# A change to a kernel

A Trainium2 kernel in raw Bass. Each change is traced through the code before it is run; then its result is given, and at the end why.

## The inputs

The reference program's inputs, by name, type and shape:

~~~text
x: float32 [3327, 256]
adj: int32 [3327, 3327]
L0_gnn_W_self: float32 [256, 256]
L0_gnn_b_self: float32 [256]
L0_gnn_W_nb: float32 [256, 256]
L0_gnn_b_nb: float32 [256]
L0_gnn_W_comb: float32 [512, 256]
L0_gnn_b_comb: float32 [256]
L0_ffn_W_q: float32 [256, 2048]
L0_ffn_keys: float32 [8, 128, 2, 128]
L0_ffn_down_embed: float32 [32768, 256]
L0_ffn_up_embed: float32 [32768, 256]
~~~

## The kernel

This version passes the check below. Parts that the changes do not touch are left out, as marked.

~~~python
from contextlib import ExitStack
import numpy as np
import concourse.bass as bass
from concourse import mybir
from concourse.alu_op_type import AluOpType as ALU
ACT = mybir.ActivationFunctionType
AX = mybir.AxisListType
F32, F16, BF16, I32 = mybir.dt.float32, mybir.dt.float16, mybir.dt.bfloat16, mybir.dt.int32
P = 128
D = 256
# ... lines 11 to 16 stand in the diff
SLOTS = [(i0 + a) * TOPK + b for i0, ni, nj in RECTS for a in range(ni) for b in range(nj)]
S = len(SLOTS)
assert all(i * TOPK + j in SLOTS for i in range(TOPK) for j in range(TOPK) if (i + 1) * (j + 1) <= TOPK)
def graph_and_experts(nc, x, adj_t, wself_t, wnb_t, wcomb, bcols, bcomb, wq_t, keys_t, down_t, up, out):
    N = x.shape[0]
    T = (N + P - 1) // P
    LAST = N - (T - 1) * P
    CA = 20
    PH = 2 * HEADS
    assert T % 2 == 0
    GROUPS = [(T * g // 4, T * (g + 1) // 4) for g in range(4)]
    with ExitStack() as ctx:
        def sb(name, shape, dt=F32):
            return ctx.enter_context(nc.sbuf_tensor(name, shape, dt))
        def psum(name, shape, dt=F32):
            return ctx.enter_context(nc.psum_tensor(name, shape, dt))
        def sem(name):
            return ctx.enter_context(nc.semaphore(name))
        xs = sb("xs", [P, T, D])
# ... lines 36 to 42 stand in the diff
        up_rows = sb("up_rows", [3, P], BF16)
        down_sb = sb("down_sb", [P, KD, S])
        up_sb = sb("up_sb", [S, D])
        ident = sb("ident", [P, P])
        neg_half = sb("neg_half", [P, T])
# ... lines 48 to 56 stand in the diff
        keys_in = x1_flat[:, (KD + PH) * D:(KD + PH) * D + PH * KEYS].rearrange("p (q k) -> p q k", q=PH)
        wc_in = gelu_all[:].rearrange("p t s -> p (t s)")[:, 0:4 * D].rearrange("p (k d) -> p k d", k=4)
        st6 = sb("st6", [P, T, 6])
        mv = sb("mv", [P, T, 2])
        rs0 = sb("rs0", [P, T])
# ... lines 62 to 65 left out
        mask = sb("mask", [P, 2, T, P], F16)
# ... lines 67 to 69 left out
        xs_cur = sb("xs_cur", [P, 2, D])
        x_cur = sb("x_cur", [P, 2, D])
        lhs4 = sb("lhs4", [P, 4, P])
        r1 = sb("r1", [P, D])
        st6b = sb("st6b", [P, 6])
# ... lines 75 to 88 stand in the diff
        taken = sb("taken", [P, HEADS, S])
        rem1 = sb("rem1", [P, HEADS, S])
# ... lines 91 to 100 stand in the diff
        wt = sb("wt", [S, P])
        up_keep = sb("up_keep", [P, D])
        out_sb = sb("out_sb", [P, 2, D])
        agg_ps = [psum(f"agg_ps{b}", [P, 512]) for b in range(2)]
        tp_ps = psum("tp_ps", [P, 4, P])
        ob_bank = psum("ob_bank", [P, 512])
        ob_ps = ob_bank[:, 0:D]
        sim_ps = [psum(f"sim_ps{b}", [P, 4, KEYS]) for b in range(2)]
        tp2_ps = psum("tp2_ps", [P, 512])
        up_ps = psum("up_ps", [P, 512])
        h_ps, wt_ps = tp2_ps[:, D:D + S], up_ps[0:S, D:D + P]
        x_in = [sem(f"x_in{g}") for g in range(len(GROUPS))]
        fold_in, small_in, expert_in = sem("fold_in"), sem("small_in"), sem("expert_in")
        filled, ident_ready, zeroed = sem("filled"), sem("ident_ready"), sem("zeroed")
        stat_steps, stats_x, rstd_x = sem("stat_steps"), sem("stats_x"), sem("rstd_x")
# ... lines 116 to 121 stand in the diff
        agg_done, deg_step, rdeg_ready, aggn_ready = sem("agg_done"), sem("deg_step"), sem("rdeg_ready"), sem("aggn_ready")
        tp_done, lhs_ready, ob_done, r1_ready, x1_ready = (
# ... lines 124 to 129 stand in the diff
        ranked, cand_ready, below_ready, e1_ready, top_ready, drop_ready, e16_ready, taken_ready, z_step, zrec_ready = (
            sem("ranked"), sem("cand_ready"), sem("below_ready"), sem("e1_ready"), sem("top_ready"),
            sem("drop_ready"), sem("e16_ready"), sem("taken_ready"), sem("z_step"), sem("zrec_ready"))
        up_kept = sem("up_kept")
        steps = [sem("steps_even"), sem("steps_odd")]
        pool_step, w_ready, wt_done, wt_ready, up_done, out_ready = (
            sem("pool_step"), sem("w_ready"), sem("wt_done"), sem("wt_ready"), sem("up_done"), sem("out_ready"))
        apart_dve, apart_act, apart_pool, apart_pe = sem("apart_dve"), sem("apart_act"), sem("apart_pool"), sem("apart_pe")
        def wait_apart(eng, s, value, own):
            eng.wait_ge(s, value)
            eng.sem_inc(own, 1)
        def tiles_loop(eng, first, last, offsets, step):
            lo_i = 2 - min(offsets) + (-min(offsets)) % 2
            n2 = (T - 1 - max(offsets) - lo_i + 1) // 2
            for i in range(first, lo_i):
                step(i, i % 2, lambda off, i=i: 0 <= i + off < T)
            with eng.Fori(lo_i // 2, lo_i // 2 + n2) as pair:
                step(pair * 2, 0, lambda off: True)
                step(pair * 2 + 1, 1, lambda off: True)
            for i in range(lo_i + 2 * n2, last + 1):
                step(i, i % 2, lambda off, i=i: 0 <= i + off < T)
        def loads(t, b):
            return 8 * (t - b) + 16
        def at_least(eng, s, value):
            if type(value) is not int or value > 0:
                eng.wait_ge(s, value)
        block = ctx.enter_context(nc.Block())
        @block.sync
        def _(sp):
            def load_x(g):
                t0, t1 = GROUPS[g]
                if t1 < T:
                    sp.dma_start(xs[:, t0:t1, :],
                                 x[t0 * P:t1 * P, :].rearrange("(t p) d -> p t d", p=P)).then_inc(x_in[g], 16)
                    return
                sp.dma_start(xs[:, t0:T - 1, :],
                             x[t0 * P:(T - 1) * P, :].rearrange("(t p) d -> p t d", p=P)).then_inc(x_in[g], 16)
                sp.wait_ge(zeroed, 1)
                sp.dma_start(xs[0:LAST, T - 1, :], x[(T - 1) * P:N, :]).then_inc(x_in[g], 16)
            def load_small():
                sp.dma_start(wc_in, wcomb.rearrange("(c p) d -> p c d", p=P)).then_inc(small_in, 16)
                sp.dma_start(wn_in[:], wnb_t.rearrange("(c p) d -> p c d", p=P)).then_inc(small_in, 16)
                sp.dma_start(ws_in, wself_t.rearrange("(c p) d -> p c d", p=P)).then_inc(small_in, 16)
                sp.dma_start(b_in[:], bcols).then_inc(small_in, 16)
                sp.dma_start(bc_in[:], bcomb).then_inc(small_in, 16)
            def spread_bias():
                sp.wait_ge(cvec_ready, 6)
                sp.dma_start(cbias[:], cpart[:]).then_inc(bias_in, 16)
            def load_raw(t, b):
                at_least(sp, inv_ready, t - 1)
                at_least(sp, mask_rest, t - 1)
                sp.dma_start(raw[:, b], adj_t[bass.ds(t, 1)].rearrange("o p c i -> (o p) c i")).then_inc(raw_loaded[b], 16)
            def load_cur(t, b):
                if type(t) is int and t == 0:
                    sp.wait_ge(xs_ready, T)
                at_least(sp, tp_done, t - 1)
                at_least(sp, x1_ready, t - 1)
                sp.dma_start(xs_cur[:, b], xs[:, bass.ds(t, 1), :].rearrange("p o d -> p (o d)")).then_inc(xs_loaded[b], 16)
                rows = LAST if type(t) is int and t == T - 1 else P
                sp.dma_start(x_cur[0:rows, b], x[bass.ds(t * P, rows), :]).then_inc(x_loaded[b], 16)
            def store(t, b):
                sp.wait_ge(out_ready, t + 1)
                rows = LAST if type(t) is int and t == T - 1 else P
                sp.dma_start(out[bass.ds(t * P, rows), :], out_sb[0:rows, b]).then_inc(stored[b], 16)
            def step(i, b, live):
                if live(5):
                    load_raw(i + 5, 1 - b)
                if live(3) and not (type(i) is int and i == -3):
                    load_cur(i + 3, 1 - b)
                if live(-4):
                    store(i - 4, b)
            load_x(0)
            load_x(1)
            load_small()
# ... lines 204 to 216 stand in the diff
        @block.gpsimd
        def _(pool):
            pool.memset(ident[:], 0.0).then_inc(filled, 1)
            pool.memset(neg_half[:], -0.5).then_inc(filled, 1)
            pool.memset(eps[:], EPS).then_inc(filled, 1)
# ... lines 222 to 228 stand in the diff
                r = slice(*GROUPS[g])
                pool.wait_ge(stats_x, GROUPS[g][1])
                pool.tensor_tensor(rs0[:, r], mv[:, r, 1], eps[:, r], ALU.add).then_inc(rstd_x, 1)
                pool.wait_ge(rstd_x, 2 * g + 1)
                pool.tensor_tensor(rs1[:, r], rs0[:, r], neg_half[:, r], ALU.pow).then_inc(rstd_x, 1)
            def low_of_x(g):
                r = slice(*GROUPS[g])
                pool.wait_ge(hi_ready, g + 1)
                pool.tensor_tensor(lo[:, r], xs[:, r], hi[:, r, 0:D], ALU.subtract).then_inc(lo_ready, 1)
            def pairs(t, b):
                wait_apart(pool, ranked, 4 * t + 4, apart_pool)
                slot = 0
                for i0, ni, nj in RECTS:
                    o = cand[:, b, :, slot:slot + ni * nj].rearrange("p h (i j) -> p h i j", j=nj)
                    sx = s16[:, b, 0, :, i0:i0 + ni].rearrange("p h (i o) -> p h i o", o=1)
                    sy = s16[:, b, 1, :, 0:nj].rearrange("p h (o j) -> p h o j", o=1)
                    last = pool.tensor_tensor(o, sx.to_broadcast([P, HEADS, ni, nj]),
                                              sy.to_broadcast([P, HEADS, ni, nj]), ALU.add)
                    slot += ni * nj
                last.then_inc(cand_ready, 1)
            def fall(t, b):
                at_least(pool, e1_ready, t)
                wait_apart(pool, cand_ready, t + 1, apart_pool)
                pool.tensor_tensor(below[:], cand[:, b], cand[:, b, :, 0:1].to_broadcast([P, HEADS, S]),
                                   ALU.subtract).then_inc(below_ready, 1)
            def fall_top(t):
                at_least(pool, e16_ready, t)
                wait_apart(pool, top_ready, t + 1, apart_pool)
                pool.tensor_tensor(drop[:], top[:], top[:, :, 0:1].to_broadcast([P, HEADS, TOPK]),
                                   ALU.subtract).then_inc(drop_ready, 1)
            def weigh(t):
                def chain(n):
                    wait_apart(pool, pool_step, 5 * t + n, apart_pool)
                pool.wait_ge(e1_ready, t + 1)
                wait_apart(pool, taken_ready, t + 1, apart_pool)
                pool.tensor_tensor(sel[:], e1[:], taken[:], ALU.mult).then_inc(pool_step, 1)
                chain(1)
                wait_apart(pool, zrec_ready, t + 1, apart_pool)
                pool.tensor_tensor(prob[:], sel[:],
                                   zrec[:].rearrange("p (h o) -> p h o", o=1).to_broadcast([P, HEADS, S]),
                                   ALU.mult).then_inc(pool_step, 1)
            def sum_heads(t):
                def chain(n):
                    wait_apart(pool, pool_step, 5 * t + n, apart_pool)
                chain(2)
                pool.tensor_tensor(half4, prob[:, 0:4], prob[:, 4:8], ALU.add).then_inc(pool_step, 1)
                chain(3)
                pool.tensor_tensor(half2, half4[:, 0:2], half4[:, 2:4], ALU.add).then_inc(pool_step, 1)
                chain(4)
                pool.tensor_tensor(coef[:], half2[:, 0], half2[:, 1], ALU.add).then_inc(pool_step, 1)
                chain(5)
            def scale_by_gelu(t, b):
                at_least(pool, wt_done, t)
                wait_apart(pool, gelu_ready, t + 2 - b, apart_pool)
                pool.tensor_tensor(w[:], coef[:], gelu_all[:, bass.ds(t, 1), :].rearrange("p o s -> p (o s)"),
                                   ALU.mult).then_inc(w_ready, 1)
            def residual(t, b):
                wait_apart(pool, r1_ready, t + 1, apart_pool)
                wait_apart(pool, x_loaded[b], loads(t, b), apart_pool)
# ... lines 288 to 297 stand in the diff
                wait_apart(pool, up_kept, t + 1, apart_pool)
                pool.tensor_tensor(out_sb[:, b], up_keep[:], x1[:, bass.ds(t, 1), :].rearrange("p o d -> p (o d)"),
                                   ALU.add).then_inc(out_ready, 1)
            def mask_part(t, b):
                wait_apart(pool, raw_loaded[b], loads(t, b), apart_pool)
                if type(t) is not int or t > 1:
                    wait_apart(pool, agg_done, t - 1, apart_pool)
                pool.tensor_scalar(mask[:, b, CA:T], raw[:, b, CA:T], 1.0, 0.0, ALU.min,
                                   ALU.max).then_inc(mask_rest, 1)
            def step(i, b, live):
                if live(-2):
# ... lines 309 to 329 stand in the diff
            rstd_of_x(2)
# ... lines 331 to 337 stand in the diff
                act.wait_ge(folded, 1)
                act.copy(wab[:, 0:2], tp_ps[:].rearrange("p (a b) k -> p a (b k)", a=2)).then_inc(fold_kept, 1)
                act.wait_ge(folded, 2)
                act.copy(wab[:, 2:4], tp2_ps[:].rearrange("p (a d) -> p a d", a=2)).then_inc(fold_kept, 1)
            def keep_wsim(n):
# ... lines 343 to 348 stand in the diff
                act.copy(hi[:, r, 0:D], xs[:, r]).then_inc(hi_ready, 1)
            def mask_inv(t, b):
                act.wait_ge(raw_loaded[b], loads(t, b))
                at_least(act, mask_act, t)
                act.activation(inv[:], raw[:, b, 0:CA], ACT.Relu, bias=1.0, scale=-1.0).then_inc(inv_ready, 1)
            def mask_of(t, b):
                act.wait_ge(inv_ready, t + 1)
                at_least(act, agg_done, t - 1)
                act.activation(mask[:, b, 0:CA], inv[:], ACT.Relu, bias=1.0, scale=-1.0).then_inc(mask_act, 1)
            def mean(t, b):
                act.wait_ge(rdeg_ready, t + 1)
                act.activation(aggn[:], agg_ps[b][:, 0:D], ACT.Copy, scale=rdeg[:, b:b + 1]).then_inc(aggn_ready, 1)
            def keep_lhs(t):
                act.wait_ge(tp_done, t + 1)
                act.copy(lhs4[:], tp_ps[:]).then_inc(lhs_ready, 1)
            def relu(t):
# ... lines 365 to 382 stand in the diff
            def exp(t):
                act.wait_ge(below_ready, t + 1)
                at_least(act, pool_step, 5 * t - 4)
                act.activation(e1[:], below[:], ACT.Exp).then_inc(e1_ready, 1)
            def exp_top(t):
                act.wait_ge(drop_ready, t + 1)
                at_least(act, z_step, t)
                act.activation(e16[:], drop[:], ACT.Exp).then_inc(e16_ready, 1)
            def mark(t):
                act.wait_ge(top_ready, t + 1)
                at_least(act, pool_step, 5 * t - 4)
                act.activation(taken[:], rem2[:], ACT.Relu, bias=minus_one[:], scale=2.0 / TAKEN).then_inc(taken_ready, 1)
            def keep_up(t):
                act.wait_ge(up_done, t + 1)
                at_least(act, out_ready, t)
                act.copy(up_keep[:], up_ps[:, 0:D]).then_inc(up_kept, 1)
            def keep_wt(t):
# ... lines 400 to 432 stand in the diff
                if live(-2):
                    keep_wt(i - 2)
            high_of_x(0)
            keep_wab()
            high_of_x(1)
            mask_inv(0, 0)
# ... lines 439 to 452 stand in the diff
        @block.vector
        def _(dve):
            dve.memset(xs[:, T - 1, :], 0.0).then_inc(zeroed, 1)
            dve.memset(minus_one[:], -1.0).then_inc(zeroed, 1)
            def mask_part(t):
                dve.wait_ge(raw_loaded[t], 16)
                dve.tensor_scalar(mask[:, t, CA:T], raw[:, t, CA:T], 1.0, 0.0, ALU.min, ALU.max).then_inc(mask_rest, 1)
            def stats_of_x(g):
                t0, t1 = GROUPS[g]
                dve.wait_ge(x_in[g], 32 if t1 == T else 16)
                for t in range(t0, t1):
                    dve.bn_stats(st6[:, t], xs[:, t]).then_inc(stat_steps, 1)
# ... lines 465 to 467 left out
            def normalise_x(g):
                t0, t1 = GROUPS[g]
                dve.wait_ge(rstd_x, 2 * g + 2)
                dve.tensor_scalar(rs2[:, t0:t1], rs1[:, t0:t1], UP, None, ALU.mult).then_inc(scale_x, 1)
                dve.wait_ge(scale_x, g + 1)
                for t in range(t0, t1):
                    dve.tensor_scalar(xs[:, t], xs[:, t], mv[:, t, 0:1], rs2[:, t:t + 1], ALU.subtract,
                                      ALU.mult).then_inc(xs_ready, 1)
            stats_of_x(0)
            stats_of_x(1)
            normalise_x(0)
            stats_of_x(2)
            normalise_x(1)
            stats_of_x(3)
# ... lines 482 to 500 stand in the diff
                dve.wait_ge(deg_step, t + 1)
                dve.reciprocal(rdeg[:, b:b + 1], deg1[:, b:b + 1]).then_inc(rdeg_ready, 1)
            count = [0, 0]
            def signal(ins, b):
                count[b] += 1
                ins.then_inc(steps[b], 1)
                return count[b]
            def rank(t, b, sb_, g):
                wait_apart(dve, sim_ready, 4 * t + g + 1, apart_dve)
                if type(t) is not int or t > 1:
# ... lines 511 to 513 left out
                done = [signal(dve.max(best[k][:, 0:8], sim_sb[:, b, q]), sb_) for k, q in enumerate(rows)]
                for k, q in enumerate(rows):
                    dve.wait_ge(steps[sb_], done[k])
                    done[k] = signal(dve.match_replace(rest[:, k], best[k][:, 0:8], sim_sb[:, b, q], TAKEN), sb_)
# ... lines 518 to 523 left out
            def take(t, b, sb_, h0):
                hs = range(h0, h0 + 4)
                if h0 == 0:
                    wait_apart(dve, cand_ready, t + 1, apart_dve)
                    if type(t) is not int or t > 0:
                        wait_apart(dve, drop_ready, t, apart_dve)
                        wait_apart(dve, taken_ready, t, apart_dve)
                n = {h: signal(dve.max(top[:, h, 0:8], cand[:, b, h]), sb_) for h in hs}
                for h in hs:
                    dve.wait_ge(steps[sb_], n[h])
                    n[h] = signal(dve.match_replace(rem1[:, h], top[:, h, 0:8], cand[:, b, h], TAKEN), sb_)
# ... lines 535 to 544 left out
            def norm(t):
                dve.wait_ge(e16_ready, t + 1)
                dve.tensor_reduce(zsum[:], e16[:], AX.X, ALU.add).then_inc(z_step, 1)
                dve.wait_ge(z_step, t + 1)
                at_least(dve, pool_step, 5 * t - 3)
                dve.reciprocal(zrec[:], zsum[:]).then_inc(zrec_ready, 1)
            def stats(t):
                wait_apart(dve, x1_ready, t + 1, apart_dve)
# ... lines 553 to 588 stand in the diff
            for dst, src, c0 in ((tp_ps[:].rearrange("p (a b) k -> p a (b k)", a=2), wn_in, 2),
                                 (tp2_ps[:].rearrange("p (a d) -> p a d", a=2), ws_in, 0)):
                for m in range(KD):
                    for k in range(KD):
                        mm = pe.matmul(dst[:, m], src[:, k, m * P:(m + 1) * P], wc_in[:, c0 + k], start=(k == 0),
                                       stop=(k == KD - 1))
                mm.then_inc(folded, 1)
            for c in range(4):
                mm = pe.matmul(up_ps[0:1, 0:D], b_in[:, c:c + 1], wc_in[:, c], start=(c == 0), stop=(c == 3))
            mm.then_inc(folded, 1)
            def fold_sim(n):
                if n == 0:
                    pe.wait_ge(fold_in, 32)
                if n > 1:
                    pe.wait_ge(fold_kept, n + 1)
                for a in range(4):
                    q = 4 * (n // 2) + a
                    mm = pe.matmul(sim_ps[n % 2][:, a], wq_in[:, q, (n % 2) * P:(n % 2 + 1) * P], keys_in[:, q],
                                   start=True, stop=True)
                mm.then_inc(folded, 1)
            def aggregate(t, b, c0, c1):
                if c0 == 0:
                    pe.wait_ge(mask_act, t + 1)
                    pe.wait_ge(mask_rest, t + 1)
                    at_least(pe, aggn_ready, t - 1)
                for c in range(c0, c1):
                    if type(t) is int and t == 0:
                        for g in range(len(GROUPS)):
                            if c == GROUPS[g][0]:
                                pe.wait_ge(hi_ready, g + 1)
                                if g < 3:
                                    pe.wait_ge(lo_ready, g + 1)
                                else:
                                    pe.wait_ge(lo_last, 1)
                    if c > 0:
                        pe.matmul(agg_ps[b][:, 0:D], mask[:, b, c], lo[:, c], start=False, stop=False)
                    mm = pe.matmul(agg_ps[b][:, 0:D + 1], mask[:, b, c], hi[:, c, 0:D + 1], start=(c == 0),
                                   stop=(c == T - 1))
                    if c == 0:
                        pe.matmul(agg_ps[b][:, 0:D], mask[:, b, c], lo[:, c], start=False, stop=False)
                return mm
            def turn(t, b):
                pe.wait_ge(aggn_ready, t + 1)
                pe.wait_ge(xs_loaded[b], loads(t, b))
                at_least(pe, lhs_ready, t)
                for k in range(KD):
                    pe.transpose(tp_ps[:, k], aggn[:, k * P:(k + 1) * P], ident[:])
                for k in range(KD):
                    mm = pe.transpose(tp_ps[:, KD + k], xs_cur[:, b, k * P:(k + 1) * P], ident[:])
                mm.then_inc(tp_done, 1)
            def combine(t):
                pe.wait_ge(lhs_ready, t + 1)
                at_least(pe, r1_ready, t)
                pe.matmul(ob_ps, up_rows[:], cbias[:], start=True, stop=False)
                for q in range(4):
                    mm = pe.matmul(ob_ps, lhs4[:, q], wab[:, q], start=False, stop=(q == 3))
                mm.then_inc(ob_done, 1)
            def turn_x2(t):
                pe.wait_ge(x2_ready, t + 1)
                at_least(pe, h_ready, t)
# ... lines 649 to 671 stand in the diff
                pe.wait_ge(wt_ready, t + 1)
# ... lines 673 to 712 stand in the diff
           L0_ffn_W_q, L0_ffn_keys, L0_ffn_down_embed, L0_ffn_up_embed):
    import numpy as _np
    import concourse.bacc as _bacc
    from concourse import mybir as _mybir
    from concourse.bass_utils import run_bass_kernel_spmd as _run
# ... lines 718 to 724 left out
    keys_t = _np.asarray(L0_ffn_keys).transpose(3, 2, 0, 1).reshape(P, 2 * HEADS, KEYS)
# ... lines 726 to 750 left out
~~~

## The check

Each version is built for the chip and then run in the instruction-level simulator with its race detector on. The run must end, and the outputs must be finite and agree with the reference within bounds. A version can fail by a data race, a semaphore race, a deadlock, NaN or inf, wrong values, a read of memory that it has not written, or a refusal by the build. The simulator fills memory that was never written with NaN and refuses most reads of bytes that still belong to an earlier tile. The race detector takes semaphore waits and drains, with what follows from them, as order. Queue order serves between TensorE's matmuls and transposes, except in the row-tile case below; on another engine it does not order a compute instruction's write after an earlier compute instruction's read, whatever the distance. It also counts as data races, when nothing orders them, two engines on one PSUM bank and 32-partition quadrant, reads included; two matmuls from different row tiles of one tiling mode into one bank and quadrant; and two Pool instructions in which different Q7 cores both read or both write the same 16 partitions, the cores being counted from each operand's start partition. A wait on an engine's compute instruction covers its earlier compute instructions. Most reads of SBUF or PSUM bytes last written under another tensor's name are refused, padding included.

## Change 1, to the kernel above

~~~diff
--- before.py
+++ after.py
@@ -11,6 +11,7 @@
 KD = D // P
 HEADS, KEYS, TOPK = 8, 128, 16
 EPS = 1e-5
+TINY = 1e-30
 UP = 2048.0
 TAKEN = -(2.0 ** 127)
 RECTS = [(0, 1, 16), (1, 1, 8), (2, 2, 5), (4, 4, 3), (8, 8, 1)]
@@ -36,7 +37,9 @@
         hi = sb("hi", [P, T, D + 2], F16)
         lo = sb("lo", [P, T, D], F16)
         x1 = sb("x1", [P, T, D])
-        wsim = sb("wsim", [P, KD, PH * KEYS])
+        wsim_hi = sb("wsim_hi", [P, KD, PH * KEYS], F16)
+        wsim_lo = sb("wsim_lo", [P, KD, PH * KEYS], F16)
+        wsim_scale = sb("wsim_scale", [P, 3])
         wab = sb("wab", [P, 4, D])
         cpart = sb("cpart", [1, 3, D], BF16)
         cbias = sb("cbias", [3, D], BF16)
@@ -48,9 +51,7 @@
         eps = sb("eps", [P, T])
         minus_one = sb("minus_one", [P, 1])
         gelu_all = sb("gelu_all", [P, T, S])
-        wn_in = sb("wn_in", [P, KD, D])
         b_in = sb("b_in", [P, 4])
-        bc_in = sb("bc_in", [1, D])
         x1_flat = x1[:].rearrange("p t d -> p (t d)")
         ws_in = x1_flat[:, 0:KD * D].rearrange("p (k d) -> p k d", k=KD)
         wq_in = x1_flat[:, KD * D:(KD + PH) * D].rearrange("p (q d) -> p q d", q=PH)
@@ -75,14 +76,20 @@
         mvb = sb("mvb", [P, 2])
         veps = sb("veps", [P, 1])
         rstd = sb("rstd", [P, 1])
+        shift = sb("shift", [P, 1])
         x2 = sb("x2", [P, D])
         x2t = sb("x2t", [P, KD, P])
+        x2t_hi = sb("x2t_hi", [P, KD, P], F16)
+        x2t_lo = sb("x2t_lo", [P, KD, P], F16)
         sim_sb = sb("sim_sb", [P, 2, PH, KEYS])
-        cvec = sim_sb[0:1, 0, 0:6].rearrange("p (n a) k -> p n (a k)", n=3)
+        sim_flat = sim_sb[:].rearrange("p b q k -> p b (q k)")
+        wn_in = sim_flat[:, 0, 0:KD * D].rearrange("p (k d) -> p k d", k=KD)
+        wsim = sim_flat
         hpair = sb("hpair", [P, 2, S])
         rest = sb("rest", [P, 4, KEYS])
         s16 = sb("s16", [P, 2, 2, HEADS, TOPK])
         cand = sb("cand", [P, 2, HEADS, S])
+        cvec = cand[0:1].rearrange("p b h s -> p (b h s)")[:, 0:3 * D].rearrange("p (n d) -> p n d", n=3)
         top = sb("top", [P, HEADS, TOPK])
         drop = sb("drop", [P, HEADS, TOPK])
         e16 = sb("e16", [P, HEADS, TOPK])
@@ -91,10 +98,15 @@
         rem2 = sb("rem2", [P, HEADS, S])
         below = sb("below", [P, HEADS, S])
         e1 = sb("e1", [P, HEADS, S])
+        bc_in = e1[0:1].rearrange("p h s -> p (h s)")[:, 0:D]
         sel = sb("sel", [P, HEADS, S])
         zsum = sb("zsum", [P, HEADS])
         zrec = sb("zrec", [P, HEADS])
         prob = sb("prob", [P, HEADS, S])
+        ones_row = prob[0:1].rearrange("p h s -> p (h s)")[:, 0:P]
+        max8 = sb("max8", [P, PH // 2])
+        max1 = sb("max1", [P, 1])
+        max0 = sb("max0", [1, 1])
         half4, half2 = sel[:, 0:4], sel[:, 4:6]
         coef = sb("coef", [P, S])
         w = sb("w", [P, S])
@@ -116,6 +128,9 @@
         scale_x, xs_ready, hi_ready, lo_ready = sem("scale_x"), sem("xs_ready"), sem("hi_ready"), sem("lo_ready")
         lo_last = sem("lo_last")
         folded, fold_kept, cvec_ready, bias_in = sem("folded"), sem("fold_kept"), sem("cvec_ready"), sem("bias_in")
+        max_step, max_turned, max_spread, scale_step, hi_split, lo_split = (
+            sem("max_step"), sem("max_turned"), sem("max_spread"), sem("scale_step"), sem("hi_split"),
+            sem("lo_split"))
         raw_loaded, xs_loaded, x_loaded, stored = (
             [sem(f"{n}_{e}") for e in ("even", "odd")] for n in ("raw_loaded", "xs_loaded", "x_loaded", "stored"))
         inv_ready, mask_act, mask_rest = sem("inv_ready"), sem("mask_act"), sem("mask_rest")
@@ -124,6 +139,7 @@
             sem("tp_done"), sem("lhs_ready"), sem("ob_done"), sem("r1_ready"), sem("x1_ready"))
         st_step, mv_ready, veps_step, rstd_ready, x2_ready = (
             sem("st_step"), sem("mv_ready"), sem("veps_step"), sem("rstd_ready"), sem("x2_ready"))
+        x2hi_ready, x2lo_ready = sem("x2hi_ready"), sem("x2lo_ready")
         tp2_done, x2t_ready, sim_done, sim_ready, h_done, h_ready, gelu_ready = (
             sem("tp2_done"), sem("x2t_ready"), sem("sim_done"), sem("sim_ready"), sem("h_done"), sem("h_ready"),
             sem("gelu_ready"))
@@ -204,13 +220,13 @@
             load_x(2)
             load_x(3)
             load_raw(0, 0)
-            load_raw(1, 1)
             sp.dma_start(wq_in, wq_t).then_inc(fold_in, 16)
             sp.dma_start(keys_in, keys_t).then_inc(fold_in, 16)
+            load_cur(0, 0)
+            load_raw(1, 1)
             sp.dma_start(down_sb[:], down_t.rearrange("(c p) s -> p c s", p=P)).then_inc(expert_in, 16)
             sp.dma_start(up_sb[:], up).then_inc(expert_in, 16)
             spread_bias()
-            load_cur(0, 0)
             tiles_loop(sp, -3, T + 3, (-4, 5), step)
             for b in range(2):
                 sp.wait_ge(stored[b], 8 * T)
@@ -222,7 +238,8 @@
             pool.memset(up_rows[:], UP).then_inc(filled, 1)
             pool.memset(hi[:, :, D:D + 2], 1.0).then_inc(filled, 1)
             pool.memset(x_cur[:], 0.0).then_inc(filled, 1)
-            pool.wait_ge(filled, 6)
+            pool.memset(ones_row, 1.0).then_inc(filled, 1)
+            pool.wait_ge(filled, 7)
             pool.affine_select(out=ident[:], in_=ident[:], compare_op=ALU.not_equal, fill=1.0, base=0,
                                pattern=[[-1, P]], channel_multiplier=1).then_inc(ident_ready, 1)
             def rstd_of_x(g):
@@ -288,10 +305,17 @@
                 pool.tensor_tensor(x1[:, bass.ds(t, 1), :].rearrange("p o d -> p (o d)"), r1[:], x_cur[:, b],
                                    ALU.add).then_inc(x1_ready, 1)
             def rstd_of(t):
+                at_least(pool, x2_ready, t)
                 wait_apart(pool, mv_ready, t + 1, apart_pool)
-                pool.tensor_tensor(veps[:], mvb[:, 1:2], eps[:, 0:1], ALU.add).then_inc(veps_step, 1)
-                wait_apart(pool, veps_step, t + 1, apart_pool)
-                pool.tensor_tensor(rstd[:], veps[:], neg_half[:, 0:1], ALU.pow).then_inc(rstd_ready, 1)
+                pool.tensor_scalar(veps[:], mvb[:, 1:2], EPS, UP ** -2, ALU.add, ALU.mult).then_inc(veps_step, 1)
+                wait_apart(pool, veps_step, 2 * t + 1, apart_pool)
+                pool.tensor_tensor(rstd[:], veps[:], neg_half[:, 0:1], ALU.pow).then_inc(veps_step, 1)
+                wait_apart(pool, veps_step, 2 * t + 2, apart_pool)
+                pool.tensor_scalar(shift[:], mvb[:, 0:1], rstd[:], -1.0, ALU.mult, ALU.mult).then_inc(rstd_ready, 1)
+            def low_of_x2t(t):
+                pool.wait_ge(x2hi_ready, t + 1)
+                wait_apart(pool, x2t_ready, t + 1, apart_pool)
+                pool.tensor_tensor(x2t_lo[:], x2t[:], x2t_hi[:], ALU.subtract).then_inc(x2lo_ready, 1)
             def finish(t, b):
                 if type(t) is not int or t > 1:
                     pool.wait_ge(stored[b], loads(t, b) - 16)
@@ -309,21 +333,24 @@
                     fall_top(i - 2)
                 if live(-1):
                     pairs(i - 1, 1 - b)
+                if live(4):
+                    mask_part(i + 4, b)
+                if live(-2):
+                    weigh(i - 2)
                 if live(2):
                     residual(i + 2, b)
                 if live(-2):
-                    weigh(i - 2)
+                    sum_heads(i - 2)
                 if live(2):
                     rstd_of(i + 2)
                 if live(-2):
-                    sum_heads(i - 2)
                     scale_by_gelu(i - 2, b)
                 if live(-3):
                     finish(i - 3, 1 - b)
+                if live(2):
+                    low_of_x2t(i + 2)
                 if live(-1):
                     fall(i - 1, 1 - b)
-                if live(4):
-                    mask_part(i + 4, b)
             rstd_of_x(0)
             rstd_of_x(1)
             low_of_x(0)
@@ -331,7 +358,12 @@
             low_of_x(1)
             rstd_of_x(3)
             low_of_x(2)
-            tiles_loop(pool, -2, T + 2, (-3, 4), step)
+            residual(0, 0)
+            rstd_of(0)
+            low_of_x2t(0)
+            pool.wait_ge(mask_rest, 2)
+            mask_part(2, 0)
+            tiles_loop(pool, -1, T + 2, (-3, 4), step)
         @block.scalar
         def _(act):
             def keep_wab():
@@ -343,6 +375,11 @@
                 act.wait_ge(folded, 4 + n)
                 act.copy(wsim[:, n % 2, (n // 2) * 512:(n // 2 + 1) * 512],
                          sim_ps[n % 2][:].rearrange("p a k -> p (a k)")).then_inc(fold_kept, 1)
+            def high_of_wsim(g):
+                if g == 0:
+                    act.wait_ge(scale_step, 2)
+                act.activation(wsim_hi[:, :, g * 512:(g + 1) * 512], wsim[:, :, g * 512:(g + 1) * 512], ACT.Copy,
+                               scale=wsim_scale[:, 1:2]).then_inc(hi_split, 1)
             def high_of_x(g):
                 r = slice(*GROUPS[g])
                 act.wait_ge(xs_ready, GROUPS[g][1])
@@ -365,18 +402,25 @@
                 act.wait_ge(ob_done, t + 1)
                 at_least(act, x1_ready, t)
                 act.activation(r1[:], ob_ps, ACT.Relu, scale=1.0 / UP).then_inc(r1_ready, 1)
+            def normalise(t):
+                at_least(act, tp2_done, t)
+                wait_apart(act, rstd_ready, t + 1, apart_act)
+                act.activation(x2[:], x1[:, bass.ds(t, 1), :].rearrange("p o d -> p (o d)"), ACT.Identity,
+                               bias=shift[:], scale=rstd[:]).then_inc(x2_ready, 1)
             def keep_x2t(t):
                 act.wait_ge(tp2_done, t + 1)
+                act.copy(x2t_hi[:].rearrange("p k n -> p (k n)"), tp2_ps[:, 0:D]).then_inc(x2hi_ready, 1)
                 act.copy(x2t[:].rearrange("p k n -> p (k n)"), tp2_ps[:, 0:D]).then_inc(x2t_ready, 1)
             def keep_sim(t, b, g):
                 act.wait_ge(sim_done, 4 * t + g + 1)
                 at_least(act, ranked, 4 * t - 4)
-                act.copy(sim_sb[:, b, 4 * g:4 * g + 4], sim_ps[g % 2][:]).then_inc(sim_ready, 1)
+                act.activation(sim_sb[:, b, 4 * g:4 * g + 4], sim_ps[g % 2][:], ACT.Copy,
+                               scale=wsim_scale[:, 2:3]).then_inc(sim_ready, 1)
             def keep_h(t, b):
                 if b == 0:
                     at_least(act, gelu_ready, t)
                 act.wait_ge(h_done, t + 1)
-                act.copy(hpair[:, b], h_ps).then_inc(h_ready, 1)
+                act.activation(hpair[:, b], h_ps, ACT.Copy, scale=1.0 / UP).then_inc(h_ready, 1)
             def gelu_two(t):
                 wait_apart(act, h_ready, t + 2, apart_act)
                 act.activation(gelu_all[:, bass.ds(t, 2), :], hpair[:], ACT.Gelu).then_inc(gelu_ready, 2)
@@ -400,33 +444,34 @@
                 act.wait_ge(wt_done, t + 1)
                 act.copy(wt[:], wt_ps).then_inc(wt_ready, 1)
             def step(i, b, live):
+                if live(1):
+                    keep_sim(i + 1, 1 - b, 0)
+                    keep_sim(i + 1, 1 - b, 1)
                 if live(2):
                     mean(i + 2, b)
+                if live(1):
+                    keep_sim(i + 1, 1 - b, 2)
+                    keep_sim(i + 1, 1 - b, 3)
                 if live(-2):
                     exp_top(i - 2)
                     exp(i - 2)
-                if live(1):
-                    keep_sim(i + 1, 1 - b, 0)
                 if live(2):
                     keep_lhs(i + 2)
+                if live(-2):
+                    mark(i - 2)
                 if live(-3):
                     keep_up(i - 3)
-                if live(-2):
-                    mark(i - 2)
                 if live(1):
-                    keep_sim(i + 1, 1 - b, 1)
+                    keep_h(i + 1, 1 - b)
                 if b and live(0):
                     gelu_two(i - 1)
                 if live(2):
                     relu(i + 2)
-                if live(1):
-                    keep_sim(i + 1, 1 - b, 2)
-                    keep_sim(i + 1, 1 - b, 3)
-                    keep_h(i + 1, 1 - b)
                 masking = live(4)
                 if masking:
                     mask_inv(i + 4, b)
                 if live(2):
+                    normalise(i + 2)
                     keep_x2t(i + 2)
                 if masking:
                     mask_of(i + 4, b)
@@ -439,14 +484,21 @@
             mask_of(0, 0)
             high_of_x(2)
             high_of_x(3)
+            mean(0, 0)
+            keep_wsim(0)
+            keep_wsim(1)
+            keep_lhs(0)
+            keep_wsim(2)
+            keep_wsim(3)
+            relu(0)
+            for n in range(4, PH // 2):
+                keep_wsim(n)
             mask_inv(1, 1)
             mask_of(1, 1)
-            mean(0, 0)
-            keep_lhs(0)
-            relu(0)
-            for n in range(PH // 2):
-                keep_wsim(n)
+            normalise(0)
             keep_x2t(0)
+            for g in range(4):
+                high_of_wsim(g)
             mask_inv(2, 0)
             mask_of(2, 0)
             tiles_loop(act, -1, T + 2, (-3, 4), step)
@@ -482,19 +534,40 @@
             normalise_x(2)
             mask_part(0)
             normalise_x(3)
-            r = slice(*GROUPS[3])
-            dve.wait_ge(hi_ready, 4)
-            dve.tensor_tensor(lo[:, r], xs[:, r], hi[:, r, 0:D], ALU.subtract).then_inc(lo_last, 1)
-            mask_part(1)
             dve.wait_ge(folded, 3)
             dve.wait_ge(small_in, 80)
-            dve.tensor_tensor(cvec[:, 0], up_ps[0:1, 0:D], bc_in[:], ALU.add).then_inc(cvec_ready, 1)
+            dve.tensor_tensor(cvec[:, 0], up_ps[0:1, 0:D], bc_in, ALU.add).then_inc(cvec_ready, 1)
             for n in range(3):
                 dve.wait_ge(cvec_ready, 2 * n + 1)
                 dve.tensor_copy(cpart[:, n], cvec[:, n]).then_inc(cvec_ready, 1)
                 if n < 2:
                     dve.wait_ge(cvec_ready, 2 * n + 2)
                     dve.tensor_tensor(cvec[:, n + 1], cvec[:, n], cpart[:, n], ALU.subtract).then_inc(cvec_ready, 1)
+            r = slice(*GROUPS[3])
+            dve.wait_ge(hi_ready, 4)
+            dve.tensor_tensor(lo[:, r], xs[:, r], hi[:, r, 0:D], ALU.subtract).then_inc(lo_last, 1)
+            def largest(n):
+                dve.wait_ge(fold_kept, 3 + n)
+                dve.tensor_reduce(max8[:, n:n + 1], wsim[:, n % 2, (n // 2) * 512:(n // 2 + 1) * 512], AX.X, ALU.max,
+                                  apply_absolute_value=True).then_inc(max_step, 1)
+            def scale_wsim():
+                dve.wait_ge(max_step, 8)
+                dve.tensor_reduce(max1[:], max8[:], AX.X, ALU.max).then_inc(max_step, 1)
+                dve.wait_ge(max_turned, 1)
+                dve.tensor_reduce(max0[:], up_ps[0:1, 0:P], AX.X, ALU.max).then_inc(max_step, 1)
+                dve.wait_ge(max_spread, 1)
+                dve.tensor_scalar(wsim_scale[:, 0:1], up_ps[:, P:P + 1], TINY, 2.0 ** -15, ALU.max,
+                                  ALU.mult).then_inc(scale_step, 1)
+                dve.wait_ge(scale_step, 1)
+                dve.reciprocal(wsim_scale[:, 1:2], wsim_scale[:, 0:1]).then_inc(scale_step, 1)
+                dve.tensor_scalar(wsim_scale[:, 2:3], wsim_scale[:, 0:1], 1.0 / UP, None, ALU.mult).then_inc(scale_step, 1)
+            def low_of_wsim(g):
+                dve.wait_ge(scale_step, 3)
+                dve.wait_ge(hi_split, g + 1)
+                dve.scalar_tensor_tensor(out=wsim_lo[:, :, g * 512:(g + 1) * 512],
+                                         in0=wsim[:, :, g * 512:(g + 1) * 512], scalar=wsim_scale[:, 1:2],
+                                         in1=wsim_hi[:, :, g * 512:(g + 1) * 512], op0=ALU.mult,
+                                         op1=ALU.subtract).then_inc(lo_split, 1)
             def degree(t, b):
                 dve.wait_ge(agg_done, t + 1)
                 dve.tensor_scalar(deg1[:, b:b + 1], agg_ps[b][:, D:D + 1], 1.0, None, ALU.max).then_inc(deg_step, 1)
@@ -553,36 +626,40 @@
                 dve.bn_stats(st6b[:], x1[:, bass.ds(t, 1), :].rearrange("p o d -> p (o d)")).then_inc(st_step, 1)
                 wait_apart(dve, st_step, t + 1, apart_dve)
                 dve.bn_aggr(mvb[:], st6b[:]).then_inc(mv_ready, 1)
-            def normalise(t):
-                dve.wait_ge(rstd_ready, t + 1)
-                at_least(dve, tp2_done, t)
-                dve.tensor_scalar(x2[:], x1[:, bass.ds(t, 1), :].rearrange("p o d -> p (o d)"), mvb[:, 0:1], rstd[:],
-                                  ALU.subtract, ALU.mult).then_inc(x2_ready, 1)
             def step(i, b, live):
                 if count[1 - b]:
                     dve.wait_ge(steps[1 - b], count[1 - b])
                     dve.sem_clear(steps[1 - b])
                 count[1 - b] = 0
                 count[b] = 0
-                if live(2):
-                    degree(i + 2, b)
                 if live(0):
                     rank(i, b, b, 0)
-                if live(-2):
-                    norm(i - 2)
+                if live(2):
+                    degree(i + 2, b)
                 if live(0):
                     rank(i, b, b, 1)
                     rank(i, b, b, 2)
+                if live(-2):
+                    norm(i - 2)
                 if live(2):
                     stats(i + 2)
                 if live(0):
                     rank(i, b, b, 3)
-                if live(2):
-                    normalise(i + 2)
                 if live(-1):
                     take(i - 1, 1 - b, b, 0)
                     take(i - 1, 1 - b, b, 4)
-            tiles_loop(dve, -2, T + 1, (-2, 2), step)
+            degree(0, 0)
+            for n in range(4):
+                largest(n)
+            mask_part(1)
+            largest(4)
+            stats(0)
+            for n in range(5, PH // 2):
+                largest(n)
+            scale_wsim()
+            for g in range(4):
+                low_of_wsim(g)
+            tiles_loop(dve, -1, T + 1, (-2, 2), step)
         @block.tensor
         def _(pe):
             pe.wait_ge(small_in, 80)
@@ -649,23 +726,24 @@
                 for k in range(KD):
                     mm = pe.transpose(tp2_ps[:, k * P:(k + 1) * P], x2[:, k * P:(k + 1) * P], ident[:])
                 mm.then_inc(tp2_done, 1)
-            def similar(t, gs):
-                if 0 in gs:
-                    pe.wait_ge(x2t_ready, t + 1)
-                if type(t) is int and t == 0:
-                    pe.wait_ge(fold_kept, 10)
-                for g in gs:
+            def similar(t):
+                wait_apart(pe, x2lo_ready, t + 1, apart_pe)
+                for g in range(4):
+                    if type(t) is int and t == 0:
+                        pe.wait_ge(lo_split, g + 1)
                     at_least(pe, sim_ready, 4 * t + g - 1)
                     for k in range(KD):
-                        mm = pe.matmul(sim_ps[g % 2][:].rearrange("p a k -> p (a k)"), x2t[:, k],
-                                       wsim[:, k, g * 512:(g + 1) * 512], start=(k == 0), stop=(k == KD - 1))
+                        for lhs, rhs in ((x2t_hi, wsim_hi), (x2t_hi, wsim_lo), (x2t_lo, wsim_hi)):
+                            mm = pe.matmul(sim_ps[g % 2][:].rearrange("p a k -> p (a k)"), lhs[:, k],
+                                           rhs[:, k, g * 512:(g + 1) * 512], start=(k == 0 and rhs is wsim_hi and lhs is x2t_hi),
+                                           stop=(k == KD - 1 and lhs is x2t_lo))
                     mm.then_inc(sim_done, 1)
             def descend(t):
                 for k in range(KD):
                     mm = pe.matmul(h_ps, x2t[:, k], down_sb[:, k], start=(k == 0), stop=(k == KD - 1))
                 mm.then_inc(h_done, 1)
             def turn_w(t):
-                at_least(pe, out_ready, t)
+                at_least(pe, up_kept, t)
                 wait_apart(pe, w_ready, t + 1, apart_pe)
                 pe.transpose(wt_ps, w[:], ident[:]).then_inc(wt_done, 1)
             def ascend(t):
@@ -673,40 +751,40 @@
                 pe.matmul(up_ps[:, 0:D], wt[:], up_sb[:], start=True, stop=True).then_inc(up_done, 1)
             def step(i, b, live):
                 if live(1):
-                    similar(i + 1, (0,))
+                    similar(i + 1)
                 if live(2):
                     turn(i + 2, b)
+                if live(1):
+                    descend(i + 1)
                 if live(-3):
                     ascend(i - 3)
-                if live(1):
-                    similar(i + 1, (1,))
                 if live(2):
                     combine(i + 2)
-                if live(1):
-                    similar(i + 1, (2, 3))
-                    descend(i + 1)
                 if live(3):
-                    aggregate(i + 3, 1 - b, 0, 13)
+                    aggregate(i + 3, 1 - b, 0, 16)
                 if live(2):
                     turn_x2(i + 2)
                 if live(3):
-                    aggregate(i + 3, 1 - b, 13, T).then_inc(agg_done, 1)
+                    aggregate(i + 3, 1 - b, 16, T).then_inc(agg_done, 1)
                 if live(-2):
                     turn_w(i - 2)
             pe.wait_ge(ident_ready, 1)
             aggregate(0, 0, 0, T).then_inc(agg_done, 1)
-            aggregate(1, 1, 0, 9)
-            pe.wait_ge(fold_kept, 2)
+            fold_sim(0)
+            fold_sim(1)
             turn(0, 0)
-            aggregate(1, 1, 9, 18)
+            fold_sim(2)
+            fold_sim(3)
             pe.wait_ge(bias_in, 16)
             combine(0)
-            aggregate(1, 1, 18, T).then_inc(agg_done, 1)
-            for n in range(4):
+            for n in range(4, 8):
                 fold_sim(n)
             turn_x2(0)
-            for n in range(4, 8):
-                fold_sim(n)
+            pe.wait_ge(max_step, 9)
+            pe.matmul(up_ps[0:1, 0:P], max1[:], ident[:], start=True, stop=True).then_inc(max_turned, 1)
+            pe.wait_ge(max_step, 10)
+            pe.matmul(up_ps[:, P:P + 1], ones_row, max0[:], start=True, stop=True).then_inc(max_spread, 1)
+            aggregate(1, 1, 0, T).then_inc(agg_done, 1)
             pe.wait_ge(expert_in, 32)
             tiles_loop(pe, -1, T + 2, (-3, 3), step)
 def kernel(x, adj, L0_gnn_W_self, L0_gnn_b_self, L0_gnn_W_nb, L0_gnn_b_nb, L0_gnn_W_comb, L0_gnn_b_comb,
~~~

### Trace

1. Hunks in order.
- Constants: `TINY` is added.
- Buffers: fp32 `wsim` is replaced by F16 `wsim_hi`, `wsim_lo` and by `wsim_scale`. `wn_in` and `wsim` become views of `sim_sb`, `cvec` of `cand`, `bc_in` of `e1`, and `ones_row` of `prob`. `shift`, `x2t_hi`, `x2t_lo`, `max8`, `max1`, `max0` are new.
- Semaphores: `max_step` to `lo_split`, `x2hi_ready`, `x2lo_ready`.
- Sync: `load_cur(0, 0)` moves earlier, `load_raw(1, 1)` later.
- Pool: seventh memset, three-step `rstd_of`, `low_of_x2t`, reordered step, tile 0 peeled.
- Scalar: `high_of_wsim`, `normalise`, scaled `keep_sim` and `keep_h`, reordered step and prologue.
- Vector: `cvec` work earlier, `largest`, `scale_wsim`, `low_of_wsim`, `normalise` gone, tile 0 peeled.
- Tensor: fp16 `similar(t)`, two small matmuls into `up_ps`, `turn_w` waits `up_kept`, new step order, aggregate split at 16.

2. Space and view sizes. The fp32 `wsim` took 2·2048·4 = 16384 bytes per partition; the two F16 halves take 8192 each, the same. `wn_in` (2048) and `bc_in` (1024) leave, and `x2t_hi` and `x2t_lo` bring 1024 plus small columns, so usage falls. S = 16+8+10+12+8 = 54, so `cand` holds 864 elements for 768 of `cvec`, `e1` 432 for 256, and `prob` 432 for 128. All fit.

3. Does `keep_wsim(0)` overwrite `wn_in` too early? It writes `sim_flat[:, 0, 0:512]` after `act.wait_ge(folded, 4 + n)`. The tensor engine read `wn_in` before folded 1, so this closes. `bc_in` and `cvec` are read by the vector engine before any `ranked`, and Pool's `pairs(0)` waits `ranked` 4, so those views are free by then. `ones_row` is written before `pool.wait_ge(filled, 7)`, with seven memsets, and PE waits `ident_ready`.

4. Does `keep_sim(0, 0, g)` overwrite `wsim` while it is read? It waits `sim_done` g+1. Before that matmul PE waited `lo_split` g+1, and the vector engine waited `hi_split` g+1 before it. Both reads of group g are finished. Tile 1 writes the other half after `sim_done` 5, behind all four groups. Closed.

5. Prologue cycle? PE: aggregate(0), fold_sim 0 and 1, turn(0), fold_sim 2 and 3, combine(0), fold_sim 4 to 7, turn_x2(0). Scalar: mean(0), keep_wsim 0 and 1, keep_lhs(0), keep_wsim 2 and 3, relu(0), keep_wsim 4 to 7, masks of tile 1, normalise(0). fold_sim(2) needs `fold_kept` 3, given by keep_wsim(0). fold_sim(7) needs 8, given by keep_wsim(5). normalise(0) needs Pool's rstd_of(0), which needs stats(0) behind largest(4), `fold_kept` 7, given by keep_wsim(4). scale_wsim then needs `max_turned`, issued by PE after turn_x2(0). No cycle here.

6. Scale chain. Eight `largest` give max_step 8, `max1` 9, `max0` 10; PE waits 9 and then 10. `scale_step` goes 1, 2, 3, all on the vector engine. High values are at most 32768, below the fp16 limit. x2 carries UP = 2048, and a normalised row of 256 stays below 16, so below 32768. `keep_sim` multiplies by scale/UP and `keep_h` by 1/UP, so the factors cancel. `up_ps` is read by the vector engine between matmuls that wait on it; PE's next write there is turn_w(0), behind similar(0)'s waits for `lo_split`, which the vector engine raises after the last of these reads. The K=1 matmul sits at row tile 0, like its neighbours.

7. `x2t_lo` reuse: Pool waits `x2t_ready` t+1, behind `tp2_done` t+1, which PE signals after similar(t-1). `keep_x2t(t)` also follows Pool's read of t-1, because similar(t-1) waited `x2lo_ready` t. `mvb` is rewritten after `x1_ready` t+2, a Pool instruction issued after `rstd_of(t)`, so its last read is covered. Closed.

8. `turn_w(t)` with `at_least(pe, up_kept, t)`: the bank was last read by keep_up(t-1), which raises `up_kept` to t. In step i, ascend(i-3) comes before turn_w(i-2) on PE, and the scalar engine reaches keep_up(i-3) in its own step. The wait itself is the right count.

9. Scalar step order: does any wait depend on a later instruction of the same queue? The new order is keep_sim 0 and 1, mean, keep_sim 2 and 3, exp_top, exp, keep_lhs, mark, keep_up, `keep_h(i + 1, 1 - b)`, then `if b and live(0): gelu_two(i - 1)`. Before the change keep_h stood after gelu_two. `keep_h` contains
`if b == 0: at_least(act, gelu_ready, t)`
and `gelu_two` ends in `.then_inc(gelu_ready, 2)`. The first trips:
- i = -1, b = 1: keep_h(0, 0), at_least with 0, no wait. live(0) is false.
- i = 0, b = 0: keep_h(1, 1), no gelu wait, and no gelu_two since b is 0.
- i = 1, b = 1: keep_h(2, 0) emits `act.wait_ge(gelu_ready, 2)`. `gelu_ready` is 0. Its first raise is gelu_two(0), queued next on this same engine.

10. Could another engine raise `gelu_ready`? In the printed scalar code its only increment is in `gelu_two`, and the first call is the one at i = 1. Pool only waits on it, in scale_by_gelu. The wait also protects `hpair[:, 0]`, which still holds tile 0 for gelu_two(0), so the value 2 is a true need of the code. Each engine runs its own instruction stream, and the Trainium skill gives ScalarE a strict FIFO queue, so gelu_two(0) cannot pass the blocked wait. Any schedule reaches this cycle.

11. Is something met before it? Up to i = 1 the scalar engine passes keep_sim(2), mean(3) and keep_lhs(3). keep_sim(2) needs `ranked` 4, from rank(0) in vector step 0. mean(3) needs degree(3) in vector step 1 behind rank(1, 0). turn(3) follows similar(2), whose `x2lo_ready` 3 comes from Pool step 0. These are met. exp_top(-1), mark(-1) and keep_up(-2) are not live. So the queue arrives at keep_h(2, 0) and stays. PE then stops in turn_x2(3), waiting `h_ready` 3 (keep_h(2)), and the rest follows.

12. Remaining: operand forms. `tensor_scalar` with a [P, 1] scalar and an immediate, `scalar_tensor_tensor` with both SBUF inputs starting at partition 0, and fp16 operands on both sides of each matmul in `similar` show no broken rule. Whether `tensor_reduce` takes `apply_absolute_value` is not something the Trainium skill says.

13. Weighing: views, scale chain and fp16 split are ordered by the waits above. The certain fault is the scalar queue waiting at i = 1 for `gelu_ready` 2, which only the following gelu_two(0) can give. It holds on every schedule and nothing found comes first. The forecast is a hang.

Verdict before the run: it deadlocks (chance of passing: 3 in 100).

### Result

The version deadlocked.

~~~text
DeadlockException: Deadlock detected!
simulate(): machine quiescent with 5 timeline(s) still parked — deadlock:
  Core 0: ACT waits for an instruction of its own.
  The program has branches, so an instruction said to be still to come may never run.
  Core 0: ACT is stuck at I-1339 (EventSemaphore, just before kernel.py:423): gelu_ready (Sem161) is 0 and must be >= 2. ACT I-1343 (Activation, kernel.py:426) would add 2, but comes 4 instructions after this wait, on the same engine; 5 more instructions would add to it.
  Core 0: DVE is stuck at I-2269 (EventSemaphore, just before kernel.py:626): x1_ready (Sem147) is 3 and must be >= 4. PL I-382 (TensorTensor, kernel.py:305) would add 1, but comes 2 instructions after I-379, where PL is stuck; 8 more instructions would add to it.
  Core 0: PL is stuck at I-379 (EventSemaphore, just before kernel.py:305): r1_ready (Sem146) is 3 and must be >= 4. ACT I-1346 (Activation, kernel.py:404) would add 1, but comes 6 instructions after I-1339, where ACT is stuck; 8 more instructions would add to it.
  Core 0: PE is stuck at I-4006 (EventSemaphore, just before kernel.py:727): x2_ready (Sem152) is 3 and must be >= 4. ACT I-1353 (Activation, kernel.py:408) would add 1, but comes 10 instructions after I-1339, where ACT is stuck; 8 more instructions would add to it.
  Core 0: SP is stuck at I-104 (EventSemaphore, just before kernel.py:197): inv_ready (Sem136) is 5 and must be >= 6. ACT I-1349 (Activation, kernel.py:390) would add 1, but comes 8 instructions after I-1339, where ACT is stuck; 6 more instructions would add to it.
~~~

## Trying a fix

Steps 9 and 10 found this fault: ACT is stuck at I-1339 because `gelu_ready` is 0 and must be >= 2, and I-1343, 4 instructions later on ACT, is the first that would add 2. A repair can put `gelu_two` ahead of `keep_h`, keeping the wait that protects `hpair`.

~~~diff
--- before.py
+++ after.py
@@ -462,8 +462,8 @@
                 if live(-3):
                     keep_up(i - 3)
+                if b and live(0):
+                    gelu_two(i - 1)
                 if live(1):
                     keep_h(i + 1, 1 - b)
-                if b and live(0):
-                    gelu_two(i - 1)
                 if live(2):
                     relu(i + 2)
~~~

At i = 1 `gelu_two(0)` needs `h_ready` 2, which `keep_h(1, 1)` gave in step 0; it raises `gelu_ready` to 2 and `keep_h(2, 0)` then passes. Later pairs repeat this, and `relu`, `normalise` and `keep_wt` keep their places. No buffer or count changes. The remaining risk is a race or a wrong value in the reordered steps that the early stop hid; the printed waits for `x2t`, `tp2_ps` and `up_ps` appear to close. Chance of passing: 88 in 100.

The patched version passed the check.

The pass confirms that the swap removes the self-wait and that the simulator found nothing behind it; the patched version was not run on a chip. The patch cures the fault. It keeps the `gelu_ready` wait that guards `hpair`, and gives up only the new place of `keep_h` before `gelu_two`. The other hunks passed together, and none was tested alone. No other printed place needs the same mend.

## Why change 1 failed

The rule comes from the code: for even t above 0, `keep_h(t, 0)` waits for `gelu_ready` to reach t, and only `gelu_two`, on the same queue, raises it. Before the change `gelu_two(i - 1)` stood ahead of `keep_h(i + 1, 1 - b)` in the step, which protected these lines.

A chip would hang too: the Trainium skill's PSUM page gives ScalarE a strict FIFO queue (a chip was not run).

The trace in hindsight. The forecast was right. Step 9 decided it, and step 10 closed the ways out; both hold.

Step 11 is false where it says PE stops "in turn_x2(3), waiting `h_ready` 3". `turn_x2` first waits for `x2_ready` t+1, and the message shows PE there, with 3 where 4 is needed, because `normalise(3)` stands behind the blocked wait.

Step 12 left `apply_absolute_value` open; the build accepted it, and the patched version keeps it and passes.

To carry over. When calls are reordered within one engine's step, take every pair of calls whose order changed, and check the waits of the call now ahead against the increments of the call now behind, from the first trip in which the wait has a positive value.
